# First-layer message path moved to three bf16 parts: product split on GpSimd, wider gather rows, bf16 one-hot matmuls, and a re-timed sort schedule

A Trainium2 kernel in raw Bass, reviewed for correctness before it was run.

## The reference

~~~python
import numpy as np
import jax
import jax.numpy as jnp
def _softmax(x, axis=-1):
    return jax.nn.softmax(x, axis=axis)
def _gelu(x):
    return jax.nn.gelu(x, approximate=True)
def _silu(x):
    return jax.nn.silu(x)
def _sigmoid(x):
    return jax.nn.sigmoid(x)
def _layernorm(x, axis=-1, eps=1e-05):
    m = jnp.mean(x, axis=axis, keepdims=True)
    v = jnp.var(x, axis=axis, keepdims=True)
    return (x - m) / jnp.sqrt(v + eps)
def _scatter_add(tgt, idx, src, axis=0):
    return tgt.at[idx].add(src)
def _segment_sum(src, seg, n):
    return jax.ops.segment_sum(src, seg, n)
kernel_name = 'mk_gnn_resnorm_d2_gnn_r8_ed14ac'
def setup_inputs(seed: int=0):
    np.random.seed(seed)
    _w = jnp.asarray
    def _rec_inputs():
        import jax
        import jax.numpy as jnp
        _gk = jax.random.key(seed)
        x = -0.0003713 + 1 * jax.random.normal(jax.random.fold_in(_gk, 1), (6250, 256), jnp.float32)
        _s = jax.random.randint(jax.random.fold_in(_gk, 2), (50000,), 0, 6250, jnp.int32)
        _d = jax.random.randint(jax.random.fold_in(_gk, 3), (50000,), 0, 6250, jnp.int32)
        _loop = jnp.arange(6250, dtype=jnp.int32)
        src = jnp.concatenate([_s, _d, _loop])
        dst = jnp.concatenate([_d, _s, _loop])
        _o = jnp.argsort(dst, stable=True)
        src = src[_o]
        dst = dst[_o]
        edge_type_8 = jax.random.randint(jax.random.fold_in(_gk, 12), (106250,), 0, 8, jnp.int32)
        return (x, src, dst, edge_type_8)
    x, src, dst, edge_type_8 = _rec_inputs()
    def _L0_gnn_setup():
        import jax, jax.numpy as jnp
        import numpy as np
        N_NODES = 6250
        N_EDGES = 100000
        D_IN = 256
        D_OUT = 256
        key = jax.random.key(seed)
        k1, k2, k3, k4 = jax.random.split(key, 4)
        bound = 1.0 / np.sqrt(D_IN)
        vertex_features = jax.random.normal(k1, (N_NODES, D_IN), dtype=jnp.float32)
        edge_index = jax.random.randint(k2, (2, N_EDGES), 0, N_NODES, dtype=jnp.int32)
        w0 = jax.random.uniform(k3, (D_IN, D_OUT), minval=-bound, maxval=bound, dtype=jnp.float32)
        w1 = jax.random.uniform(k4, (D_IN, D_OUT), minval=-bound, maxval=bound, dtype=jnp.float32)
        return {'vertex_features': vertex_features, 'edge_index': edge_index, 'w0': w0, 'w1': w1}
    _L0_gnn_all = _L0_gnn_setup()
    _L0_gnn_in = {k: v for k, v in _L0_gnn_all.items() if k in ('w0', 'w1')}
    del _L0_gnn_all
    def _L1_gnn_setup():
        import jax, jax.numpy as jnp
        import numpy as np
        N, E, R, H, D = (3750, 37500, 8, 8, 32)
        IN_F = 256
        NEG_SLOPE = 0.2
        key = jax.random.key(seed)
        k = jax.random.split(key, 6)
        x = jax.random.normal(k[0], (N, IN_F), dtype=jnp.float32)
        W = jax.random.normal(k[1], (R, H * D, IN_F), dtype=jnp.float32) * 0.05
        attn_src = jax.random.normal(k[2], (H, D), dtype=jnp.float32) * 0.1
        attn_dst = jax.random.normal(k[3], (H, D), dtype=jnp.float32) * 0.1
        edge_index = jax.random.randint(k[4], (2, E), 0, N, dtype=jnp.int64) if jax.config.read('jax_enable_x64') else jax.random.randint(k[4], (2, E), 0, N, dtype=jnp.int32)
        edge_type = jax.random.randint(k[5], (E,), 0, R, dtype=edge_index.dtype)
        return dict(x=x, W=W, attn_src=attn_src, attn_dst=attn_dst, edge_index=edge_index, edge_type=edge_type)
    _L1_gnn_all = _L1_gnn_setup()
    _L1_gnn_in = {k: v for k, v in _L1_gnn_all.items() if k in ('W', 'attn_src', 'attn_dst')}
    del _L1_gnn_all
    return {'x': x, 'src': src, 'dst': dst, 'edge_type_8': edge_type_8, 'L0_gnn_w0': _L0_gnn_in['w0'], 'L0_gnn_w1': _L0_gnn_in['w1'], 'L1_gnn_W': _L1_gnn_in['W'], 'L1_gnn_attn_src': _L1_gnn_in['attn_src'], 'L1_gnn_attn_dst': _L1_gnn_in['attn_dst']}
def reference(x, src, dst, edge_type_8, L0_gnn_w0, L0_gnn_w1, L1_gnn_W, L1_gnn_attn_src, L1_gnn_attn_dst):
    import jax
    import jax.numpy as jnp
    def _L0_gnn_ref(vertex_features, edge_index, w0, w1):
        import jax, jax.numpy as jnp
        import numpy as np
        N_NODES = 6250
        N_EDGES = 100000
        D_IN = 256
        D_OUT = 256
        w0_features = vertex_features @ w0
        w1_features = vertex_features @ w1
        dst, src = (edge_index[0], edge_index[1])
        messages = w1_features[src]
        neighbours = jax.ops.segment_sum(messages, dst, num_segments=vertex_features.shape[0])
        return jax.nn.relu(w0_features + neighbours)
    def _L1_gnn_ref(x, W, attn_src, attn_dst, edge_index, edge_type):
        import jax, jax.numpy as jnp
        import numpy as np
        N, E, R, H, D = (3750, 37500, 8, 8, 32)
        IN_F = 256
        NEG_SLOPE = 0.2
        n = x.shape[0]
        r = W.shape[0]
        h, d = attn_src.shape
        h_all = jnp.einsum('nf,rof->rno', x, W).reshape(r, n, h, d)
        src, dst = (edge_index[0], edge_index[1])
        h_src = h_all[edge_type, src]
        h_dst = h_all[edge_type, dst]
        scores = jnp.einsum('ehd,hd->eh', h_src, attn_src) + jnp.einsum('ehd,hd->eh', h_dst, attn_dst)
        scores = jnp.where(scores > 0, scores, NEG_SLOPE * scores)
        amax = jnp.maximum(jax.ops.segment_max(scores, dst, num_segments=n), 0.0)
        w = jnp.exp(scores - amax[dst])
        denom = jax.ops.segment_sum(w, dst, num_segments=n) + 1e-12
        w = w / denom[dst]
        msg = h_src * w[..., None]
        out = jax.ops.segment_sum(msg, dst, num_segments=n)
        return out.reshape(n, h * d)
    edge_index = jnp.stack([src, dst])
    x = _layernorm(x + _L0_gnn_ref(x, edge_index, L0_gnn_w0, L0_gnn_w1), axis=-1)
    x = _layernorm(x + _L1_gnn_ref(x, L1_gnn_W, L1_gnn_attn_src, L1_gnn_attn_dst, edge_index, edge_type_8), axis=-1)
    return x
_drawn_inputs = setup_inputs
def setup_inputs(seed=0):
    import zlib
    import numpy as np
    out = dict(_drawn_inputs(seed))
    spreads = {}
    factors = {}
    for name, (base, spread) in spreads.items():
        noise = np.random.default_rng([zlib.crc32(name.encode()), seed]).standard_normal(out[name].shape)
        drawn = base * np.exp(spread * noise) if base else spread * noise
        out[name] = jnp.asarray(drawn.astype(out[name].dtype))
    for name, factor in factors.items():
        out[name] = (out[name] * factor).astype(out[name].dtype)
    return out
~~~

## The kernel before

This version passed the check below.

Parts that the change does not touch are left out, as marked.

~~~python
from contextlib import ExitStack
import concourse.bass as bass
from concourse import mybir
P = 128
F32 = mybir.dt.float32
BF16 = mybir.dt.bfloat16
F16 = mybir.dt.float16
I32 = mybir.dt.int32
ALU = mybir.AluOpType
ACT = mybir.ActivationFunctionType
X = mybir.AxisListType.X
BIG = 1.0e30
NO_NODE = 8191.0
LN_EPS = 1e-5
DEN_EPS = 1e-12
SLOPE = 0.2
def graph_layers(nc, x, xT, src, dst, etype, w0, w1, W, WT, attn_src, attn_dst, out):
    N, D = x.shape
    E = src.shape[0]
    R = W.shape[0]
    H, HD = attn_src.shape
    DC = D // P
    NT = -(-N // P) + 1
    NT += NT % 2
    NP_ = NT * P
    ET = -(-E // P)
    TAIL = E - (ET - 1) * P
    B = P // H
    NB = -(-(ET + NT - 2) // B)
    STEPS = B * NB
    BLK = -(-STEPS // P)
    KP = BLK * P
    FULL = (ET - 1) // P
    REST = (ET - 1) - FULL * P
    RH = R * H
    AW = D + H
    KW = 2 * P + 2
    SLOTS = B + 1
    assert D == H * HD and B * H == P
    BK = NT // 2
    SPAN = 2 * P
    KR = BLK * P
    FULLR = E // KR
    PP = 2
    TBG = PP * BLK
    TB = 2 * TBG
    NBT = -(-(-(-E // KR)) // (2 * PP))
    NG2 = 2 * NBT
    HC = P // 4
    WW = (TBG * P + BK * (2 * HC - 2)) // HC
    NPAIR = -(-BK // 2)
    HIGH = 4096
    SIDES = P // HC
    COLS = -(-((E + BK * (P - 1)) // P) // 8) * 8
    NG = COLS // 4
    RING = 5
    SEL = 3
    OH = COLS // 2
    MASKED = 9
    EARLY = 6
    GOES_AT, Q_AT = 35, 40
    assert WW <= P and COLS <= KR and OH <= 512 and E <= P * KR and NP_ * 512 < 2 ** 24
    assert WW * HC < HIGH and HIGH * HIGH <= 2 ** 24 and KR < HIGH and NPAIR <= 16
    assert OH % 4 == 0 and OH <= 512 and NT - 1 - Q_AT <= NBT // 2 and 2 * NBT * PP <= P
    def dram(name, shape, dt):
        return nc.dram_tensor(name, shape, dt, kind="Internal").ap()
    edge_rows_d = dram("edge_rows_d", [KP, 4 * P], F32)
    step_tile_d = dram("step_tile_d", [KP], I32)
    y_d = dram("y_d", [NP_, D], F32)
    ha_d = dram("ha_d", [NP_ - P, R * AW], F32)
    x1_d = dram("x1_d", [NP_, D], F32)
    kl_d = dram("kl_d", [KP * H, KW], F32)
    near_d = dram("near_d", [KP * P], BF16)
    last_d = dram("last_d", [1 + KP], F32)
    first_d = dram("first_d", [KP + 1], F32)
    whole_d = dram("whole_d", [2, KP], F32)
    level_d = dram("level_d", [KP // B, 2 * H * SLOTS], F32)
    with ExitStack() as ctx:
        def sb(name, shape, dt):
            return ctx.enter_context(nc.sbuf_tensor(name, shape, dt))
        def sem(name):
            return ctx.enter_context(nc.semaphore(name))
        nodes = sb("nodes", [P, NT * AW], F32)
        RW = 25600
        region = sb("region", [P, RW], F32)
        ZW = 4864 + NT * RH
        edge_z = sb("edge_z", [P, ZW], F32)
        type_t = sb("type_t", [P, KP], F32)
        local_t = sb("local_t", [P, KP], F32)
        idx_t = sb("idx_t", [P, KP], I32)
        ident = sb("ident", [P, P], F32)
        iota_row = sb("iota_row", [P, P], F32)
        iota_n = sb("iota_n", [P, SPAN], F32)
        pick = sb("pick", [P, H * SLOTS], F32)
        ones = sb("ones", [P, 1], F32)
        part = sb("part", [P, 1], F32)
# ... lines 97 to 102 left out
        ps = ctx.enter_context(nc.psum_tensor("ps", [P, 8, 512], F32))
# ... lines 104 to 142 left out
        GA = o
# ... lines 144 to 158 left out
        halves = [view16(region, 4 * KR + 2 * P * n, 2, 2, P) for n in range(2)]
        sides = view(region, 7 * KR, NG2, 2, SIDES)
        same = [view16(region, 3 * KR + HC * TB // 2 * n, TB // 2, HC, 2) for n in range(2)]
        w_h, p_h = [view16(region, 5 * KR + KR // 2 * n, KR) for n in range(2)]
        grid_p = view16(region, 6 * KR, HC, 2)
        grid_w = view16(region, 6 * KR + HC, WW, 2)
        assert HC * TB <= KR and TB % 4 == 0 and HC + WW <= KR and COLS <= KR and 4 * P <= KR
        assert NG2 * 2 * SIDES <= KR
        q_i = view(region, 9 * KR, KR).bitcast(I32)
        w_f = view(region, 10 * KR, KR)
        masks = [view(region, GA + KR // 2 * t, KR // 2).bitcast(BF16) for t in range(NPAIR)]
        cells_i = view(region, RW - COLS, COLS).bitcast(I32)
        assert GA + NPAIR * KR // 2 <= RW - COLS
        win = [view16(region, GA, TB, WW)] + [view16(region, GA + TB * WW // 2 * n, TB // 2, WW, 2) for n in range(1, 4)]
        at = [view16(region, GA + 2 * TB * WW + TB * HC * n, 2, TB // 2, HC, 2) for n in range(3)]
        iota_h = view16(region, RW - COLS - COLS // 2, COLS)
        assert GA + 2 * TB * WW + 3 * TB * HC + KR <= RW - COLS - COLS // 2
        o = 0
        y_idx = view(edge_z, o, COLS).bitcast(I32); o += COLS
        y_local = view(edge_z, o, COLS); o += COLS
        w01 = view(edge_z, o, DC, 2 * D); o += 2 * DC * D
        x_t = [view(edge_z, o + 2 * DC * P * n, DC, 2 * P) for n in range(2)]; o += 4 * DC * P
        y_two = [view(edge_z, o + 2 * D * n, 2, D) for n in range(2)]; o += 4 * D
        misc = view(nodes, NT * D, NT * H)
        assert o <= 4864
# ... lines 184 to 214 left out
        acol = misc[:, 96:96 + 2 * DC].rearrange("p (a c) -> p a c", a=2)
        hsel = misc[:, 104:108]
        tmp4 = misc[:, 112:116]
        four_i = misc[:, 128:256].bitcast(I32)
        pt_i = misc[:, 256:257].bitcast(I32)
        blk = misc[:, 264:264 + DC * 2 * H].rearrange("p (c n) -> p c n", c=DC)
        center, minus_one = misc[:, 360:361], misc[:, 361:362]
        o = prep_end
        wT_sb = view(region, o, DC, R * D); o += DC * R * D
        x_two = [view(region, o + 2 * D * h, 2, D) for h in range(2)]; o += 4 * D
        h_out = view(region, o, R, AW); o += R * AW
        h_rows = [h_out] + [view(region, o + R * AW * n, R, AW) for n in range(2)]
        assert 2 * R * AW <= 4 * D * RING
        rows0 = [view(region, o + 4 * D * n, 4, D) for n in range(RING)]; o += 4 * D * RING
        sel0 = [view(region, o + 4 * SPAN * n, 4, SPAN) for n in range(SEL)]; o += 4 * SPAN * SEL
        assert o <= RW
        o = 2 * COLS
        xts = [view(edge_z, o + 2 * DC * P * h, 2, DC, P) for h in range(2)]; o += 4 * DC * P
        xn = [view(edge_z, o + 2 * D * h, 2, D) for h in range(2)]; o += 4 * D
        tmp = [view(edge_z, o + 2 * D * h, 2, D) for h in range(2)]; o += 4 * D
        assert o <= 4864
        b_sb = view(edge_z, 4864, NT * RH)
        w_first = view(edge_z, 4864, R - 2, DC, D)
        w_last = [view(base, 0, DC, D) for base in (type_t, idx_t.bitcast(F32))]
        w_nat = [w_first[:, r, :, :] for r in range(R - 2)] + w_last
        assert (R - 2) * DC * D <= NT * RH and DC * D <= KP
        stats = [sb(f"stats{h}", [P, 6], F32) for h in range(2)]
# ... lines 242 to 278 left out
        assert o <= 4864
        o = 0
        den = view(region, o, NT, H); o += NT * H
        rden = view(region, o, NT, H); o += NT * H
        res = [view(region, o + 2 * D * h, 2, D) for h in range(8)]; o += 16 * D
        fin = [view(region, o + D * h, D) for h in range(8)]; o += 8 * D
        minus_mean = [view(region, o + 2 * h, 2) for h in range(4)]; o += 8
        shift = [view(region, o + 2 * h, 2) for h in range(4)]; o += 8
        moments_at = [view(region, o + 4 * h, 2, 2) for h in range(4)]; o += 16
        veps_at = [view(region, o + 2 * h, 2) for h in range(4)]; o += 8
        rstd_at = [view(region, o + 2 * h, 2) for h in range(4)]; o += 8
        names = """pads_set edges_in acol_in w_in iotas setup sort_ps sort_in y_ps y_done y_kept bt_made masked counted v_made
            goes_made cells_made scans summed wp_made split_made grids_made at_made at_filled win_v win_a moved halves_made s_near s_made
            o_ps y_ready segs0 sel0_near sel0_made added0 pool_turns rows_stored firsts_made step_rows steps_stored
            tables_ps tables_out local_out lasts_io near_kept firsts_io kl_kept links_io links_made wT_in relu_made
            stats_made stats_seen aggr_made veps_made rstd_made xn_made xt_ps xts_made unit_made unit_copied h_stored jobs_made
            begun mask_made st_near st_made b_made prod_made bsel_made z_made zl_made turned sloped run_made
            hm_made lev_ps lev_in swept picked_made fore_made drop_made carry_kept peaked shifted factors fm_made fm_ps
            scaled exps w_turned w_ready aparts sel_made acc_zero msgs segs added den_made rden_made res_made sum_made
            x2_ps fin_made""".split()
        (pads_set, edges_in, acol_in, w_in, iotas, setup, sort_ps, sort_in, y_ps, y_done, y_kept, bt_made, masked,
         counted, v_made, goes_made, cells_made, scans, summed, wp_made, split_made, grids_made, at_made, at_filled, win_v, win_a, moved,
         halves_made, s_near, s_made, o_ps, y_ready, segs0, sel0_near, sel0_made, added0, pool_turns, rows_stored,
         firsts_made, step_rows, steps_stored, tables_ps, tables_out, local_out, lasts_io, near_kept, firsts_io,
         kl_kept, links_io, links_made, wT_in, relu_made, stats_made, stats_seen, aggr_made, veps_made, rstd_made,
         xn_made, xt_ps, xts_made, unit_made, unit_copied, h_stored, jobs_made, begun, mask_made, st_near, st_made,
         b_made, prod_made, bsel_made, z_made, zl_made, turned, sloped, run_made, hm_made, lev_ps, lev_in, swept,
         picked_made, fore_made, drop_made, carry_kept, peaked, shifted, factors, fm_made, fm_ps, scaled, exps,
         w_turned, w_ready, aparts, sel_made, acc_zero, msgs, segs, added, den_made, rden_made, res_made, sum_made,
         x2_ps, fin_made) = [sem(n) for n in names]
        xt_in = [sem(f"xt_in{h}") for h in range(2)]
        y_stored = [sem(f"y_stored{h}") for h in range(2)]
        x1_kept = [sem(f"x1_kept{h}") for h in range(2)]
        near_in = [sem(f"near_in{h}") for h in range(2)]
# ... lines 313 to 320 left out
        ITN = NT // 2
        assert NT % 2 == 0
        SU = {}
        PS = {"counts": 1, "v": 2, "goes": 3, "q": 4, "bucket": 5, "wab": 6}
        IN = {"v": 2, "goes": 3, "q": 5, "w_f": 6, "bucket": 8, "cells": 8, "wab": 11}
# ... lines 326 to 340 left out
        def window_ready(eng, k):
            if on_scalar(k):
                eng.wait_ge(win_a, k // 4 + 1)
            else:
                eng.wait_ge(win_v, k - k // 4)
        AT = {"pads": 0, "wab": 1, "rows": 3, "firsts": 4, "tiles": 5, "gather": 19, "local": 22, "turn": 22, "edges": 26,
              "borders": 31, "whole": 36, "links": 43}
        USED = (E + BK * (P - 1)) // P
        NU = 10 * (BK - 1) + 6
# ... lines 350 to 353 left out
        LATE = 25
# ... lines 355 to 360 left out
        def _(v):
            n = [0]
            def do(ins):
                n[0] += 1
                ins.then_inc(setup, 1)
                v.wait_ge(setup, n[0])
            v.memset(src_i, (2 * NPAIR + 2) * SPAN).then_inc(pads_set, 1)
            v.memset(dst_i, 0).then_inc(pads_set, 1)
            v.memset(minus_half[:, :], -0.5).then_inc(pads_set, 1)
# ... lines 370 to 651 left out
            def link_rows():
                NBX = KP // B
# ... lines 654 to 795 left out
            def batch(i):
# ... lines 797 to 901 left out
                if c:
# ... lines 903 to 907 left out
                    v.wait_ge(peaked, i + 3)
                    v.tensor_tensor(s_row[h], scores, peak, ALU.subtract).then_inc(shifted, 1)
            in_batches(batch)
            v.wait_ge(added, STEPS + 4)
            every = acc.rearrange("p (t n) -> p t n", n=AW)
            v.tensor_scalar(den, every[:, :, D:AW], DEN_EPS, None, ALU.add).then_inc(den_made, 1)
            v.wait_ge(den_made, 1)
            v.reciprocal(rden, den).then_inc(rden_made, 1)
# ... lines 916 to 929 left out
            def residual_stats(it):
# ... lines 931 to 933 left out
                else:
                    v.wait_ge(x2_ps, it // 2 + 1)
                v.wait_ge(aggr_made, 2 * (ITN + it))
                for h in range(2):
                    v.bn_stats(stats[h][:, :], res[it % 8][:, h, :] if par else ps[:, it // 2 % 4, h * D:(h + 1) * D]).then_inc(stats_made, 1)
                if it >= 4:
                    v.wait_ge(rstd_made, ITN + 4 * (it - 4) + 4)
                for h in range(2):
                    v.wait_ge(stats_made, 2 * (ITN + it) + h + 1)
                    v.sem_inc(stats_seen, 1)
                    v.bn_aggr(moments_at[it % 4][:, h, :], stats[h][:, :]).then_inc(aggr_made, 1)
# ... lines 945 to 953 left out
        def _(sp):
# ... lines 955 to 970 left out
                             arr[FULLR * KR:E].rearrange("(p e) -> p e", p=1)).then_inc(edges_in, 16)
            load_chunk(1)
            for a, att in enumerate((attn_src, attn_dst)):
                sp.dma_start(acol[:, a, :], att.rearrange("h d -> (h d)").rearrange("(c p) -> p c", p=P),
                             allow_slow_non_contiguous=True).then_inc(acol_in, 16)
            for it in range(ITN):
                if it == 3:
                    sp.dma_start(w_first, W[0:R - 2].rearrange("r (c p) f -> p r c f", p=P)).then_inc(w_in, 16)
                    for n in range(2):
                        sp.dma_start(w_last[n], W[R - 2 + n].rearrange("(c p) f -> p c f", p=P)).then_inc(w_in, 16)
                if it + 2 < ITN:
                    load_chunk(it + 2)
                sp.wait_ge(y_kept, 2 * it + 2)
                sp.dma_start(y_d[2 * it * P:2 * it * P + 2 * P, :].rearrange("(t p) n -> p t n", p=P),
                             y_two[it % 2]).then_inc(y_stored[it % 2], 16)
            sp.wait_ge(pads_set, 6)
            for a, arr in enumerate((dst, src, etype)):
                sp.dma_start(rows_i[:, a, 0:FULL, :],
                             arr[0:FULL * P * P].rearrange("(b p e) -> p b e", p=P, e=P)).then_inc(edges_in, 16)
                sp.dma_start(rows_i[0:REST, a, FULL, :],
                             arr[FULL * P * P:(ET - 1) * P].rearrange("(p e) -> p e", e=P)).then_inc(edges_in, 16)
                sp.dma_start(rows_i[REST:REST + 1, a, FULL, 0:TAIL],
                             arr[(ET - 1) * P:E].rearrange("(p e) -> p e", p=1)).then_inc(edges_in, 16)
            sp.dma_start(wT_sb, WT.rearrange("(c p) n -> p c n", p=P)).then_inc(wT_in, 16)
            sp.wait_ge(jobs_made, 1)
            node_regs = [sp.alloc_register(f"node_job{k}") for k in range(BK - 1)]
            sp.load(node_regs, job_row[0:1, 0:BK - 1])
# ... lines 998 to 1001 left out
            def store_step_tiles():
                sp.wait_ge(setup, SU["tiles"])
                sp.dma_start(step_tile_d.rearrange("(b p) -> p b", p=P), j_i[:, 0:BLK],
                             allow_slow_non_contiguous=True).then_inc(steps_stored, 16)
                sp.wait_ge(steps_stored, 16)
                sp.dma_start(tile_row[:, :], step_tile_d.rearrange("(a k) -> a k", a=1)).then_inc(steps_stored, 16)
            def last_edges():
                sp.wait_ge(setup, SU["lasts"])
                sp.dma_start(last_d[0:1].rearrange("(a n) -> a n", a=1), dm[0:1, 0, 0:1]).then_inc(lasts_io, 16)
                sp.dma_start(last_d[1:1 + KP].rearrange("(b p) -> p b", p=P), dm[:, :, P],
                             allow_slow_non_contiguous=True).then_inc(lasts_io, 16)
                sp.wait_ge(lasts_io, 32)
                sp.dma_start(dm[:, :, 0], last_d[0:KP].rearrange("(b p) -> p b", p=P),
                             allow_slow_non_contiguous=True).then_inc(lasts_io, 16)
                sp.wait_ge(setup, SU["near"])
                sp.dma_start(near_d.rearrange("(b p e) -> p b e", p=P, e=P), near_bf).then_inc(near_kept, 16)
            def first_steps():
                sp.wait_ge(setup, SU["firsts_kept"])
                sp.dma_start(first_d[KP:KP + 1].rearrange("(a n) -> a n", a=1), dm[0:1, 0, 0:1]).then_inc(firsts_io, 16)
                sp.dma_start(first_d[0:KP].rearrange("(b p) -> p b", p=P), kl_rows[:, :, 0],
                             allow_slow_non_contiguous=True).then_inc(firsts_io, 16)
                sp.wait_ge(firsts_io, 32)
                sp.dma_start(kl_rows[:, :, P], first_d[1:KP + 1].rearrange("(b p) -> p b", p=P),
                             allow_slow_non_contiguous=True).then_inc(firsts_io, 16)
            def store_links():
                sp.wait_ge(setup, SU["kl"])
                for n, col in enumerate((KW - 1, P + 1)):
                    sp.dma_start(whole_d[n, :].rearrange("(b p) -> p b", p=P), kl_rows[:, :, col],
                                 allow_slow_non_contiguous=True).then_inc(links_io, 16)
                sp.wait_ge(links_io, 32)
                for n in range(2):
# ... lines 1033 to 1037 left out
            def store_levels():
                sp.wait_ge(links_made, 3)
                sp.dma_start(level_d.rearrange("b n -> b n"),
                             links_x[0:KP // B, :, :, :].rearrange("p a h k -> p (a h k)")).then_inc(links_io, 16)
            def load_nodes(t):
                par = t % 2
# ... lines 1044 to 1116 left out
            sp.wait_ge(fin_made, NT - 1)
            sp.dma_start(out[(NT - 2) * P:N, :], fin[2 * ((ITN - 1) % 4)][0:N - (NT - 2) * P, :]).then_inc(stored[(ITN - 1) % 4], 16)
            for n in range(4):
                sp.wait_ge(stored[n], 32 * ((ITN + 2 - n) // 4) + (16 if n == (ITN - 1) % 4 else 0))
        @block.gpsimd
        def _(g):
# ... lines 1123 to 1126 left out
            def gather_columns(c):
                if c >= RING:
                    g.wait_ge(segs0, 4 * (c - RING) + 4)
                for u in range(4):
                    k = 4 * c + u
                    g.indirect_dma_start(rows0[c % RING][:, u, :], None, y_d,
                                         bass.IndirectOffsetOnAxis(ap=y_idx[:, k:k + 1], axis=0),
                                         bounds_check=node_bound, oob_is_err=True).then_inc(gath0[c % RING], 16)
            def gather_step_rows():
                g.wait_ge(setup, SU["tiles"])
                g.wait_ge(rows_stored, 16)
                for b in range(BLK):
                    g.indirect_dma_start(step_f[:, b, :], None, edge_rows_d,
                                         bass.IndirectOffsetOnAxis(ap=i_i[:, b:b + 1], axis=0),
                                         bounds_check=KP - 1, oob_is_err=True).then_inc(step_rows, 16)
            g.wait_ge(goes_made, 1)
            g.tensor_tensor(jumps, jumps, wd[:, 1, :].unsqueeze(1).to_broadcast([P, WW, BK]), ALU.mult).then_inc(goes_made, 1)
            for h in range(2):
                g.wait_ge(y_stored[h], 16 * ((ITN + 1 - h) // 2))
            g.wait_ge(y_ready, 1)
            def inverse_deviation(t):
                par = t % 2
                g.wait_ge(veps_made, t + 1)
                if t >= 2:
                    g.wait_ge(xn_made, 2 * t - 2)
                g.tensor_tensor(rstd[par][:, :], veps[par][:, :], minus_half[:, :], ALU.pow).then_inc(rstd_made, 1)
            for c in range(NG + LATE):
                if c < NG:
                    if 4 * c <= OH < 4 * c + 4:
# ... lines 1156 to 1164 left out
            def gather(b, s):
                for q in range(4):
                    g.wait_ge(segs, B * b + 4 * q + 4)
                    g.sem_inc(pool_turns, 1)
                    for u in range(4):
                        k = 4 * q + u
                        g.indirect_dma_start(rows[s][:, k, :], None, ha_rows,
                                             bass.IndirectOffsetOnAxis(ap=idx_t[:, B * b + k:B * b + k + 1], axis=0),
                                             bounds_check=row_bound, oob_is_err=True).then_inc(gath[s][q], 16)
            g.wait_ge(begun, 1)
            for b in range(NB):
                gather(b, b % 4)
            def finish(it):
                n = it % 4
                g.wait_ge(aggr_made, 2 * (ITN + it) + 2)
                if it >= 4:
                    g.wait_ge(fin_made, 2 * it - 6)
                g.tensor_scalar(veps_at[n], moments_at[n][:, :, 1], LN_EPS, None, ALU.add).then_inc(rstd_made, 1)
                g.tensor_scalar(minus_mean[n], moments_at[n][:, :, 0], -1.0, None, ALU.mult).then_inc(rstd_made, 1)
                g.wait_ge(rstd_made, ITN + 4 * it + 1)
                g.tensor_tensor(rstd_at[n], veps_at[n], minus_half[:, :], ALU.pow).then_inc(rstd_made, 1)
                g.wait_ge(rstd_made, ITN + 4 * it + 3)
                g.tensor_tensor(shift[n], minus_mean[n], rstd_at[n], ALU.mult).then_inc(rstd_made, 1)
            for it in range(ITN):
                finish(it)
        @block.scalar
        def _(a):
            def by_blocks(row):
                return row.rearrange("p (t b) -> p b t", b=BLK)
            def keep_products(tile):
                par, h = tile // 2 % 2, tile % 2
                a.wait_ge(y_ps, tile + 1)
                if tile >= 4 and h == 0:
                    a.wait_ge(y_stored[par], 16 * ((tile // 2 - 2) // 2 + 1))
                a.copy(y_two[par][:, h, :], ps[:, tile % 2, 0:D]).then_inc(y_kept, 1)
                a.copy(sums0[:, tile * D:(tile + 1) * D], ps[:, tile % 2, D:2 * D]).then_inc(y_done, 1)
            near_turns = [0]
            keep_products(0)
            a.wait_ge(setup, SU["midway"])
            a.wait_ge(bt_made, 1)
            for t in range(MASKED, NPAIR):
                k = t - MASKED
                if k >= 2:
                    a.wait_ge(counted, k - 1)
                a.activation(far[k % 2], bt, ACT.Abs, bias=midway[:, t:t + 1], scale=-1.0).then_inc(s_near, 1)
                near_turns[0] += 1
                a.wait_ge(s_near, near_turns[0])
                a.activation(masks[t], far[k % 2], ACT.Relu, bias=center, scale=float(2 - 2 * HIGH),
                             accum_out=cnt_all[:, t:t + 1]).then_inc(counted, 1)
                keep_products(k + 1)
            for tile in range(NPAIR - MASKED + 1, EARLY):
# ... lines 1216 to 1220 left out
            for tile in range(EARLY, Q_AT + 1):
                keep_products(tile)
                if tile == GOES_AT:
                    a.wait_ge(sort_ps, PS["goes"])
                    a.copy(goes_i[0:WW, :], ps[0:WW, 7, P:2 * P]).then_inc(sort_in, 1)
            a.copy(grid_p, iota_row[:, 0:HC].unsqueeze(2).to_broadcast([P, HC, 2])).then_inc(grids_made, 1)
            a.copy(grid_w, iota_row[:, 0:WW].unsqueeze(2).to_broadcast([P, WW, 2])).then_inc(grids_made, 1)
            a.wait_ge(sort_ps, PS["q"])
            for n, blocks in enumerate((slice(0, 4), slice(4, BLK))):
                a.activation(by_blocks(q_i)[:, blocks, :],
                             ps[:, 6 + n, 0:(blocks.stop - blocks.start) * P].rearrange("p (b t) -> p b t", t=P),
                             ACT.Relu, bias=minus_one).then_inc(sort_in, 1)
            a.wait_ge(wp_made, 2)
            a.copy(w_f, w_i).then_inc(sort_in, 1)
            a.wait_ge(sort_in, IN["w_f"])
            def windows_of(k, first, end):
                if k >= 4 and first == 0:
                    a.wait_ge(moved, k - 3)
                to = win[k % 4]
                for j in range(first, end):
                    last = a.activation(to[:, j, :], iota_row[:, 0:WW], ACT.Abs, bias=w_f[:, TB * k + j:TB * k + j + 1],
                                        scale=-1.0)
                if end == TB:
                    last.then_inc(s_near, 1)
                    near_turns[0] += 1
                    a.wait_ge(s_near, near_turns[0])
                    a.activation(to, to, ACT.Relu, bias=ones[:, 0:1], scale=-1.0).then_inc(win_a, 1)
            windows_of(0, 0, TB)
            for k in range(NBT):
                ahead = k // 4 * 4 + 4
                if ahead < NBT:
                    windows_of(ahead, TBG // 2 * (k % 4), TBG // 2 * (k % 4) + TBG // 2)
                if y_tile_at(k) is not None:
                    keep_products(y_tile_at(k))
                if k == 2:
                    a.wait_ge(sort_ps, PS["bucket"])
                    a.copy(bucket_row[0:1, 0:512], ps[0:1, 6, :]).then_inc(sort_in, 1)
                    a.copy(bucket_row[0:1, 512:KR], ps[0:1, 7, 0:KR - 512]).then_inc(sort_in, 1)
            a.wait_ge(o_ps, NBT)
            for h in range(2):
                a.activation(cells_i[:, h * OH:(h + 1) * OH], ps[:, 4 + h, 0:OH], ACT.Copy, scale=128.0).then_inc(sort_in, 1)
            a.wait_ge(y_ready, 3)
            def column_one_hots(c):
                if c >= SEL:
                    a.wait_ge(segs0, 4 * (c - SEL) + 4)
                for u in range(4):
                    last = a.activation(sel0[c % SEL][:, u, :], iota_n[:, :], ACT.Abs,
                                        bias=y_local[:, 4 * c + u:4 * c + u + 1], scale=-1.0)
                last.then_inc(sel0_near, 1)
                a.wait_ge(sel0_near, c + 1)
                a.activation(sel0[c % SEL].rearrange("p u n -> p (u n)"), sel0[c % SEL].rearrange("p u n -> p (u n)"), ACT.Relu,
                             bias=ones[:, 0:1], scale=-1.0).then_inc(sel0_made, 1)
# ... lines 1273 to 1279 left out
            def turned_tables(b):
                a.wait_ge(tables_ps, b + 1)
                cols = slice(b * P, b * P + P)
                a.copy(type_t[:, cols], ps[:, 6, 0:P])
                a.copy(idx_t[:, cols], ps[:, 6, P:2 * P]).then_inc(tables_out, 1)
            a.wait_ge(jobs_made, 1)
            table_regs = [a.alloc_register(f"table_job{k}") for k in range(BK - 1)]
            a.load(table_regs, job_row[0:1, 0:BK - 1])
            jobs = [a.snap(r, min_val=0, max_val=BK - 2) for r in table_regs] + [BK - 1]
            LONE = 2 * min(t for t in range(BK) if unit_at(t, 0) >= NG) - 1
            def copy_nodes(t):
                a.wait_ge(xt_ps, t + 1)
                a.copy(xts[t % 2], ps[:, 7, :].rearrange("p (h c n) -> p h c n", h=2, c=DC)).then_inc(xts_made, 1)
            def copy_unit(t, n, h, q):
                bank = 4 + n % 2
# ... lines 1295 to 1297 left out
                if q < 4:
                    if q == 0 and tile <= LONE:
                        a.wait_ge(h_stored, 16 * tile)
                    elif q == 0:
                        a.wait_ge(segs0, COLS)
                    a.copy(own[:, 2 * q:2 * q + 2, 0:D],
                           ps[:, bank, :].rearrange("p (r n) -> p r n", r=2)).then_inc(unit_copied, 1)
# ... lines 1305 to 1313 left out
                else:
                    a.copy(b_sb[:, ds(jobs[t] * (2 * RH) + h * RH, RH)], ps[:, bank, RH:2 * RH]).then_inc(unit_copied, 1)
            unit = 0
            for c in range(NG + LATE + 1):
# ... lines 1318 to 1392 left out
        def _(t):
# ... lines 1394 to 1398 left out
            def products(tile):
# ... lines 1400 to 1404 left out
                for c in range(DC):
                    mm = t.matmul(ps[:, tile % 2, :], lhsT=x_t[it % 2][:, c, h * P:(h + 1) * P], rhs=w01[:, c, :],
                                  start=(c == 0), stop=(c == DC - 1))
                mm.then_inc(y_ps, 1)
            for tile in range(EARLY):
                products(tile)
            t.wait_ge(counted, NPAIR - MASKED + 1)
            for n, lhsT in enumerate((earlier, batch_first, batch_past, ones[:, 0:1].to_broadcast([P, P]))):
                mm = t.matmul(ps[:, 7, BK * n:BK * n + BK], lhsT=lhsT,
                              rhs=cnt.rearrange("p t b -> p (t b)")[:, 0:BK], start=True, stop=True)
            mm.then_inc(sort_ps, 1)
            t.wait_ge(v_made, 1)
            turn_rows(v_row, 4).then_inc(sort_ps, 1)
            for tile in range(EARLY, Q_AT + 1):
                products(tile)
                if tile == GOES_AT:
                    t.wait_ge(goes_made, 3)
                    t.transpose(ps[0:WW, 7, P:2 * P], goes_row, ident[:, :]).then_inc(sort_ps, 1)
            t.wait_ge(summed, NPAIR + 2)
            t.wait_ge(sort_in, IN["goes"])
            turn_rows(q_row, 6).then_inc(sort_ps, 1)
            def move(k):
                t.wait_ge(at_filled, 2 * k + 2)
                window_ready(t, k)
                if k >= 2:
                    t.wait_ge(halves_made, k - 1)
                else:
                    t.wait_ge(sort_in, IN["v"])
                for j in range(TB):
                    mm = t.matmul(ps[0:WW, 2 + k % 2, j // TBG * 2 * HC:j // TBG * 2 * HC + 2 * HC],
                                  lhsT=win[k % 4][:, j, :] if on_scalar(k) else win[k % 4][:, j // 2, :, j % 2],
                                  rhs=at[k % 3][:, :, j // 2, :, j % 2],
                                  start=(j % TBG == 0), stop=(j % TBG == TBG - 1))
                mm.then_inc(moved, 1)
            def settle(k):
                t.wait_ge(halves_made, k + 1)
                t.wait_ge(s_made, 2 * k + 2)
                for s in range(2):
                    for n in range(2):
                        for h in range(2):
                            mm = t.matmul(ps[:, 4 + h, 0:OH], lhsT=halves[k % 2][0:WW, s, n, :],
                                          rhs=S_c[k % 2][s][0:WW, h * OH:(h + 1) * OH], start=(k == 0 and s == 0 and n == 0),
                                          stop=(k == NBT - 1 and s == 1 and n == 1))
                mm.then_inc(o_ps, 1)
            for k in range(NBT):
                move(k)
# ... lines 1451 to 1454 left out
                if k == 1:
                    t.wait_ge(setup, SU["bucket"])
                    t.wait_ge(sort_in, IN["q"])
                    for b in range(BLK):
                        mm = t.matmul(ps[0:1, 6 + b // 4, (b % 4) * P:(b % 4) * P + P], lhsT=b_f[:, b:b + 1], rhs=ident[:, :],
                                      start=True, stop=True)
                    mm.then_inc(sort_ps, 1)
            settle(NBT - 1)
            t.wait_ge(sort_in, IN["bucket"])
            t.wait_ge(y_done, NT)
            def sum_columns(c):
                t.wait_ge(gath0[c % RING], 64 * (c // RING + 1))
                t.wait_ge(sel0_made, c + 1)
                for u in range(4):
                    if c:
                        t.wait_ge(added0, 4 * (c - 1) + u + 1)
                    for h in range(2):
                        mm = t.matmul(ps[:, u, h * D:(h + 1) * D], lhsT=sel0[c % SEL][:, u, h * P:(h + 1) * P],
                                      rhs=rows0[c % RING][:, u, :], start=True, stop=True)
                    mm.then_inc(segs0, 1)
            def small_weights():
                t.wait_ge(setup, SU["blk"])
                t.wait_ge(w_in, 16 * 5)
                for fc in range(DC):
                    for r in range(R):
                        for c in range(DC):
                            mm = t.matmul(ps[:, 6, fc * 2 * RH + r * 2 * H:fc * 2 * RH + (r + 1) * 2 * H],
                                          lhsT=w_nat[r][:, c, fc * P:(fc + 1) * P], rhs=blk[:, c, :],
                                          start=(c == 0), stop=(c == DC - 1))
                mm.then_inc(sort_ps, 1)
            def first_edges():
                t.wait_ge(setup, SU["firsts"])
                t.wait_ge(sort_in, IN["wab"])
                for b in range(BLK):
                    mm = t.matmul(ps[:, 6 + b // 4, (b % 4) * P:(b % 4) * P + P], lhsT=cf[:, b:b + 1].to_broadcast([P, P]),
                                  rhs=ident[:, :], start=True, stop=True)
                mm.then_inc(firsts_made, 1)
            def turn_tables(b):
                t.wait_ge(setup, SU["local"])
# ... lines 1494 to 1499 left out
            def turn_nodes(job):
# ... lines 1501 to 1504 left out
                for h in range(2):
                    for c in range(DC):
                        mm = t.transpose(ps[:, 7, (h * DC + c) * P:(h * DC + c + 1) * P],
                                         xn[par][:, h, c * P:(c + 1) * P], ident[:, :])
                mm.then_inc(xt_ps, 1)
            def table_unit(job, n, h, q):
                par = job % 2
# ... lines 1512 to 1514 left out
                for c in range(DC):
# ... lines 1516 to 1518 left out
                    else:
                        mm = t.matmul(ps[:, 4 + n % 2, 0:2 * RH], lhsT=xts[par][:, h, c, :], rhs=wab[:, c, :],
                                      start=(c == 0), stop=(c == DC - 1))
                mm.then_inc(unit_made, 1)
            t.wait_ge(wT_in, 16)
            unit = 0
# ... lines 1525 to 1543 left out
            t.wait_ge(steps_stored, 32)
            t.wait_ge(added0, COLS)
            t.wait_ge(unit_copied, NU)
            t.wait_ge(begun, 1)
# ... lines 1548 to 1629 left out
def kernel(x, src, dst, edge_type_8, L0_gnn_w0, L0_gnn_w1, L1_gnn_W, L1_gnn_attn_src, L1_gnn_attn_dst):
# ... lines 1631 to 1644 left out
    aps = {k: nc.dram_tensor(k + "_in", a.shape, mybir.dt.from_np(a.dtype), kind="ExternalInput").ap()
           for k, a in arrays.items()}
    out = nc.dram_tensor("out", (n, d), F32, kind="ExternalOutput").ap()
# ... lines 1648 to 1651 left out
~~~

## The change

The first layer's neighbour sum used fp32 one-hot matmuls over gathered fp32 rows. Each product row `y` is now stored as three bf16 parts (high, middle and low remainder) packed into 384 words. The one-hot selectors are bf16, and three accumulating bf16 matmuls rebuild the fp32 sum at the faster PE rate. ScalarE writes the high part from PSUM, GpSimd makes the two remainders, and SP stores the packed words. `GOES_AT`, `Q_AT` and the place of the `jumps` multiply are re-timed to suit.

~~~diff
--- before.py
+++ after.py
@@ -57,17 +57,19 @@
     SEL = 3
     OH = COLS // 2
     MASKED = 9
     EARLY = 6
-    GOES_AT, Q_AT = 35, 40
+    GOES_AT, Q_AT = 33, 36
+    JUMPS_AT = 8
+    YW = 3 * D // 2
     assert WW <= P and COLS <= KR and OH <= 512 and E <= P * KR and NP_ * 512 < 2 ** 24
     assert WW * HC < HIGH and HIGH * HIGH <= 2 ** 24 and KR < HIGH and NPAIR <= 16
     assert OH % 4 == 0 and OH <= 512 and NT - 1 - Q_AT <= NBT // 2 and 2 * NBT * PP <= P
     def dram(name, shape, dt):
         return nc.dram_tensor(name, shape, dt, kind="Internal").ap()
     edge_rows_d = dram("edge_rows_d", [KP, 4 * P], F32)
     step_tile_d = dram("step_tile_d", [KP], I32)
-    y_d = dram("y_d", [NP_, D], F32)
+    y_d = dram("y_d", [NP_, YW], F32)
     ha_d = dram("ha_d", [NP_ - P, R * AW], F32)
     x1_d = dram("x1_d", [NP_, D], F32)
     kl_d = dram("kl_d", [KP * H, KW], F32)
     near_d = dram("near_d", [KP * P], BF16)
@@ -80,9 +82,9 @@
             return ctx.enter_context(nc.sbuf_tensor(name, shape, dt))
         def sem(name):
             return ctx.enter_context(nc.semaphore(name))
         nodes = sb("nodes", [P, NT * AW], F32)
-        RW = 25600
+        RW = 25888
         region = sb("region", [P, RW], F32)
         ZW = 4864 + NT * RH
         edge_z = sb("edge_z", [P, ZW], F32)
         type_t = sb("type_t", [P, KP], F32)
@@ -167,8 +169,11 @@
         q_i = view(region, 9 * KR, KR).bitcast(I32)
         w_f = view(region, 10 * KR, KR)
         masks = [view(region, GA + KR // 2 * t, KR // 2).bitcast(BF16) for t in range(NPAIR)]
         cells_i = view(region, RW - COLS, COLS).bitcast(I32)
+        y_words = [view(local_t, 0, 2, YW), view(region, RW - COLS, 2, YW)]
+        y_parts = [w.bitcast(BF16).rearrange("p t (k n) -> p t k n", k=3) for w in y_words]
+        assert 2 * YW <= COLS and 2 * YW <= KP
         assert GA + NPAIR * KR // 2 <= RW - COLS
         win = [view16(region, GA, TB, WW)] + [view16(region, GA + TB * WW // 2 * n, TB // 2, WW, 2) for n in range(1, 4)]
         at = [view16(region, GA + 2 * TB * WW + TB * HC * n, 2, TB // 2, HC, 2) for n in range(3)]
         iota_h = view16(region, RW - COLS - COLS // 2, COLS)
@@ -223,11 +228,13 @@
         wT_sb = view(region, o, DC, R * D); o += DC * R * D
         x_two = [view(region, o + 2 * D * h, 2, D) for h in range(2)]; o += 4 * D
         h_out = view(region, o, R, AW); o += R * AW
         h_rows = [h_out] + [view(region, o + R * AW * n, R, AW) for n in range(2)]
-        assert 2 * R * AW <= 4 * D * RING
-        rows0 = [view(region, o + 4 * D * n, 4, D) for n in range(RING)]; o += 4 * D * RING
-        sel0 = [view(region, o + 4 * SPAN * n, 4, SPAN) for n in range(SEL)]; o += 4 * SPAN * SEL
+        assert 2 * R * AW <= 4 * YW * RING
+        rows0 = [view(region, o + 4 * YW * n, 4, YW) for n in range(RING)]; o += 4 * YW * RING
+        parts0 = [w.bitcast(BF16).rearrange("p u (k n) -> p u k n", k=3) for w in rows0]
+        sel0 = [view(region, o + 2 * SPAN * n, 2 * SPAN).bitcast(BF16).rearrange("p (u n) -> p u n", u=4) for n in range(SEL)]
+        o += 2 * SPAN * SEL
         assert o <= RW
         o = 2 * COLS
         xts = [view(edge_z, o + 2 * DC * P * h, 2, DC, P) for h in range(2)]; o += 4 * DC * P
         xn = [view(edge_z, o + 2 * D * h, 2, D) for h in range(2)]; o += 4 * D
@@ -287,18 +294,18 @@
         moments_at = [view(region, o + 4 * h, 2, 2) for h in range(4)]; o += 16
         veps_at = [view(region, o + 2 * h, 2) for h in range(4)]; o += 8
         rstd_at = [view(region, o + 2 * h, 2) for h in range(4)]; o += 8
         names = """pads_set edges_in acol_in w_in iotas setup sort_ps sort_in y_ps y_done y_kept bt_made masked counted v_made
-            goes_made cells_made scans summed wp_made split_made grids_made at_made at_filled win_v win_a moved halves_made s_near s_made
+            goes_made y_split scans summed wp_made split_made grids_made at_made at_filled win_v win_a moved halves_made s_near s_made
             o_ps y_ready segs0 sel0_near sel0_made added0 pool_turns rows_stored firsts_made step_rows steps_stored
             tables_ps tables_out local_out lasts_io near_kept firsts_io kl_kept links_io links_made wT_in relu_made
             stats_made stats_seen aggr_made veps_made rstd_made xn_made xt_ps xts_made unit_made unit_copied h_stored jobs_made
             begun mask_made st_near st_made b_made prod_made bsel_made z_made zl_made turned sloped run_made
             hm_made lev_ps lev_in swept picked_made fore_made drop_made carry_kept peaked shifted factors fm_made fm_ps
             scaled exps w_turned w_ready aparts sel_made acc_zero msgs segs added den_made rden_made res_made sum_made
             x2_ps fin_made""".split()
         (pads_set, edges_in, acol_in, w_in, iotas, setup, sort_ps, sort_in, y_ps, y_done, y_kept, bt_made, masked,
-         counted, v_made, goes_made, cells_made, scans, summed, wp_made, split_made, grids_made, at_made, at_filled, win_v, win_a, moved,
+         counted, v_made, goes_made, y_split, scans, summed, wp_made, split_made, grids_made, at_made, at_filled, win_v, win_a, moved,
          halves_made, s_near, s_made, o_ps, y_ready, segs0, sel0_near, sel0_made, added0, pool_turns, rows_stored,
          firsts_made, step_rows, steps_stored, tables_ps, tables_out, local_out, lasts_io, near_kept, firsts_io,
          kl_kept, links_io, links_made, wT_in, relu_made, stats_made, stats_seen, aggr_made, veps_made, rstd_made,
          xn_made, xt_ps, xts_made, unit_made, unit_copied, h_stored, jobs_made, begun, mask_made, st_near, st_made,
@@ -979,11 +986,11 @@
                     for n in range(2):
                         sp.dma_start(w_last[n], W[R - 2 + n].rearrange("(c p) f -> p c f", p=P)).then_inc(w_in, 16)
                 if it + 2 < ITN:
                     load_chunk(it + 2)
-                sp.wait_ge(y_kept, 2 * it + 2)
+                sp.wait_ge(y_split, 3 * it + 3)
                 sp.dma_start(y_d[2 * it * P:2 * it * P + 2 * P, :].rearrange("(t p) n -> p t n", p=P),
-                             y_two[it % 2]).then_inc(y_stored[it % 2], 16)
+                             y_words[it % 2]).then_inc(y_stored[it % 2], 16)
             sp.wait_ge(pads_set, 6)
             for a, arr in enumerate((dst, src, etype)):
                 sp.dma_start(rows_i[:, a, 0:FULL, :],
                              arr[0:FULL * P * P].rearrange("(b p e) -> p b e", p=P, e=P)).then_inc(edges_in, 16)
@@ -1138,10 +1145,22 @@
                 for b in range(BLK):
                     g.indirect_dma_start(step_f[:, b, :], None, edge_rows_d,
                                          bass.IndirectOffsetOnAxis(ap=i_i[:, b:b + 1], axis=0),
                                          bounds_check=KP - 1, oob_is_err=True).then_inc(step_rows, 16)
-            g.wait_ge(goes_made, 1)
-            g.tensor_tensor(jumps, jumps, wd[:, 1, :].unsqueeze(1).to_broadcast([P, WW, BK]), ALU.mult).then_inc(goes_made, 1)
+            def split(it):
+                y, parts = y_two[it % 2], y_parts[it % 2]
+                g.wait_ge(y_kept, 4 * it + 4)
+                g.tensor_tensor(y, y, parts[:, :, 0, :], ALU.subtract).then_inc(y_split, 1)
+                g.wait_ge(y_split, 3 * it + 1)
+                g.tensor_copy(parts[:, :, 1, :], y).then_inc(y_split, 1)
+                g.wait_ge(y_split, 3 * it + 2)
+                g.tensor_tensor(parts[:, :, 2, :], y, parts[:, :, 1, :], ALU.subtract).then_inc(y_split, 1)
+            for it in range(ITN):
+                if it == JUMPS_AT:
+                    g.wait_ge(goes_made, 1)
+                    g.tensor_tensor(jumps, jumps, wd[:, 1, :].unsqueeze(1).to_broadcast([P, WW, BK]),
+                                    ALU.mult).then_inc(goes_made, 1)
+                split(it)
             for h in range(2):
                 g.wait_ge(y_stored[h], 16 * ((ITN + 1 - h) // 2))
             g.wait_ge(y_ready, 1)
             def inverse_deviation(t):
@@ -1194,10 +1213,12 @@
             def keep_products(tile):
                 par, h = tile // 2 % 2, tile % 2
                 a.wait_ge(y_ps, tile + 1)
                 if tile >= 4 and h == 0:
+                    a.wait_ge(y_split, 3 * (tile // 2) - 3)
                     a.wait_ge(y_stored[par], 16 * ((tile // 2 - 2) // 2 + 1))
                 a.copy(y_two[par][:, h, :], ps[:, tile % 2, 0:D]).then_inc(y_kept, 1)
+                a.copy(y_parts[par][:, h, 0, :], ps[:, tile % 2, 0:D]).then_inc(y_kept, 1)
                 a.copy(sums0[:, tile * D:(tile + 1) * D], ps[:, tile % 2, D:2 * D]).then_inc(y_done, 1)
             near_turns = [0]
             keep_products(0)
             a.wait_ge(setup, SU["midway"])
@@ -1256,8 +1277,9 @@
                     a.wait_ge(sort_ps, PS["bucket"])
                     a.copy(bucket_row[0:1, 0:512], ps[0:1, 6, :]).then_inc(sort_in, 1)
                     a.copy(bucket_row[0:1, 512:KR], ps[0:1, 7, 0:KR - 512]).then_inc(sort_in, 1)
             a.wait_ge(o_ps, NBT)
+            a.wait_ge(y_stored[1], 16 * (ITN // 2))
             for h in range(2):
                 a.activation(cells_i[:, h * OH:(h + 1) * OH], ps[:, 4 + h, 0:OH], ACT.Copy, scale=128.0).then_inc(sort_in, 1)
             a.wait_ge(y_ready, 3)
             def column_one_hots(c):
@@ -1468,10 +1490,11 @@
                 for u in range(4):
                     if c:
                         t.wait_ge(added0, 4 * (c - 1) + u + 1)
                     for h in range(2):
-                        mm = t.matmul(ps[:, u, h * D:(h + 1) * D], lhsT=sel0[c % SEL][:, u, h * P:(h + 1) * P],
-                                      rhs=rows0[c % RING][:, u, :], start=True, stop=True)
+                        for k in range(3):
+                            mm = t.matmul(ps[:, u, h * D:(h + 1) * D], lhsT=sel0[c % SEL][:, u, h * P:(h + 1) * P],
+                                          rhs=parts0[c % RING][:, u, k, :], start=(k == 0), stop=(k == 2))
                     mm.then_inc(segs0, 1)
             def small_weights():
                 t.wait_ge(setup, SU["blk"])
                 t.wait_ge(w_in, 16 * 5)
~~~

## The check

The check is the build for the chip, then a run in the instruction-level simulator with its race detector on. The run must end, and the outputs must be finite and agree with the reference within bounds. The ways it can end:

A. it passes
B. a data race: two accesses to the same memory (SBUF, PSUM or DRAM) that nothing orders, a PSUM bank conflict among them
C. a semaphore race: a wait that different increments can meet, or an increment or clear that is not ordered with a wait and can change what the wait sees
D. deadlock or hang: instructions wait on each other for ever, whether the build finds the cycle, the simulator stops, or the run times out
E. NaN or inf turns up in an output or on the way
F. wrong values: finite, but they differ from the reference by more than the check allows
G. a read of memory that was never written or still holds another tile's data, or an access out of bounds
H. the build refuses the kernel: no space, an operand or instruction that the hardware rules do not allow, or a check of the builder such as low-precision accumulation
I. the chip stops the program with an error

## The review, before the run

Constants: NT=50, ITN=25, KR=KP=896, COLS=856, OH=428, NG=214, NBT=30, YW=384.

**Split ring.**
- `keep_products` adds two to `y_kept` per tile, so `y_kept, 4 * it + 4` covers both tiles of a pair.
- GpSimd adds three to `y_split` per pair and waits on its own earlier step before each dependent one. SP's `3 * it + 3` therefore sees all three parts.
- On reuse, ScalarE waits for `3 * (tile // 2) - 3`, which is splits 0..it-2, and for the store of it-2. GpSimd's later writes to parts 1 and 2 follow through `y_kept`.
- Only one store per `y_stored[par]` is in flight. The final counts are 13 and 12 stores, matching the GpSimd waits and ScalarE's `16 * (ITN // 2)`.

**Deadlock.**
- GpSimd stops before split 8 until `goes_made` reaches 1. Splits 0..7 need only tiles 0..15.
- ScalarE can then run to tile 19 and SP can load through chunk 10.
- The `v` transpose precedes tile 6 on PE, so `goes_made` should not need a blocked tile. GOES_AT=33 comes well after the multiply.
- In the window phase 13 tiles remain, and the assert allows 15. No cycle found.

**Gather and PSUM.**
- `rows0` takes 1536 words per slot. `gath0` (64 per use) and `segs0` (4 per column group) are unchanged.
- The three matmuls for one half of a bank finish before the other half's `start`. The PSUM page says a start clears the bank's written bits but not its data, so the completed half survives.
- Both operands are bf16 and PSUM is fp32.

**Numerics.**
- Three bf16 parts carry fp32's 24 significant bits.
- Distances up to 255 are exact in bf16. Larger integers never round below 1, so the one-hots stay exact if `y_local` is integral.
- A packed fp32 word takes its exponent from a finite bf16 half, so it is never NaN. All 768 words per pair are written.

**Space.**
- The column phase grows by 2560 and shrinks by 1536 words, a net 1024. RW rises by 288, or 1152 bytes per partition.
- The visible large buffers total about 202 kB, against roughly 208 KiB usable by the SBUF page. The unseen small tensors should fit.

**Aliases, the least trusted place.**
- `y_words[0]` borrows `local_t`. Its known writer comes at column 24, after `segs0`, hence after the gathers and GpSimd's `y_stored` waits. An earlier hidden use would break this; `w_last` avoiding `local_t` in favour of a bitcast `idx_t` is a mild warning.
- `y_words[1]` occupies the `cells_i` span. ScalarE's new `y_stored[1]` wait protects the overwrite. Masks, `win`, `at` and `iota_h` are asserted to end below it. The place of `jumps` is not visible.
- If RW was raised to the minimum, `sel0` ends at RW. Then `sel0[2]` covers the second half of `cells_i`, where the old layout could reach only about its first 120 columns.
- ScalarE starts the selectors after `a.wait_ge(y_ready, 3)`. That is safe if count 3 means all of `y_local` is made, as with two index halves and then one local pass. If count 3 covers only the first half, VectorE still reads `cells_i` while `sel0[2]` is written, which is a race. The visible text does not settle this; the single wait before the loop favours the safe reading.
- `h_rows` overlays `rows0` only after `segs0, COLS`, as before.

**Build.** `cells_made` leaves the name list, and no visible line uses it. The bitcasts are over contiguous innermost dimensions.

Every visible count closes. The remaining doubt is memory reuse against lines not shown.

Chances: A 64, B 16, C 2, D 5, E 1, F 4, G 3, H 4, I 1.

Forecast: A.

## The result

The version passed the check. It also gave the right result on a Trainium2 chip.

## An earlier try

An earlier version of this change failed with a data race:

~~~text
RaceCondition: Single-core race (core 0)
WRITE(region) without proper synchronization with prior op READ(region) which is Pool instruction #78, but this WRITE is only synchronized with Pool instructions through #77.
Prior Instruction I-25683 :  PL TensorTensor wait:S[y_kept]>=96 out=[dt.float32@edge_z_set+4272:[[8064, 128], [1, 512]]] in=[dt.float32@edge_z_set+4272:[[8064, 128], [1, 512]], dt.bfloat16@region_set+49488:[[51200, 128], [768, 2], [1, 256]]] op=AluOpType.subtract  update:S[y_split]++1
Current Instruction I-28905 : ACT Activation wait:S[o_ps]>=30 out=[dt.int32@region_set+24744:[[25600, 128], [1, 428]]] in=[dt.float32@ps_set+2048:[[4096, 128], [1, 428]], 0, 128, 0] func=ActivationFunctionType.Copy  update:S[sort_in]++1
~~~

From that version to this one:

~~~diff
--- before.py
+++ after.py
@@ -77,19 +77,19 @@
     first_d = dram("first_d", [KP + 1], F32)
     whole_d = dram("whole_d", [2, KP], F32)
     level_d = dram("level_d", [KP // B, 2 * H * SLOTS], F32)
     with ExitStack() as ctx:
         def sb(name, shape, dt):
             return ctx.enter_context(nc.sbuf_tensor(name, shape, dt))
         def sem(name):
             return ctx.enter_context(nc.semaphore(name))
         nodes = sb("nodes", [P, NT * AW], F32)
-        RW = 25600
+        RW = 25888
         region = sb("region", [P, RW], F32)
         ZW = 4864 + NT * RH
         edge_z = sb("edge_z", [P, ZW], F32)
         type_t = sb("type_t", [P, KP], F32)
         local_t = sb("local_t", [P, KP], F32)
         idx_t = sb("idx_t", [P, KP], I32)
         ident = sb("ident", [P, P], F32)
         iota_row = sb("iota_row", [P, P], F32)
         iota_n = sb("iota_n", [P, SPAN], F32)
@@ -221,20 +221,19 @@
         hsel = misc[:, 104:108]
         tmp4 = misc[:, 112:116]
         four_i = misc[:, 128:256].bitcast(I32)
         pt_i = misc[:, 256:257].bitcast(I32)
         blk = misc[:, 264:264 + DC * 2 * H].rearrange("p (c n) -> p c n", c=DC)
         center, minus_one = misc[:, 360:361], misc[:, 361:362]
         o = prep_end
         wT_sb = view(region, o, DC, R * D); o += DC * R * D
         x_two = [view(region, o + 2 * D * h, 2, D) for h in range(2)]; o += 4 * D
-        h_out = view(region, 4 * KP, R, AW)
-        assert R * AW <= 3 * KP
+        h_out = view(region, o, R, AW); o += R * AW
         h_rows = [h_out] + [view(region, o + R * AW * n, R, AW) for n in range(2)]
         assert 2 * R * AW <= 4 * YW * RING
         rows0 = [view(region, o + 4 * YW * n, 4, YW) for n in range(RING)]; o += 4 * YW * RING
         parts0 = [w.bitcast(BF16).rearrange("p u (k n) -> p u k n", k=3) for w in rows0]
         sel0 = [view(region, o + 2 * SPAN * n, 2 * SPAN).bitcast(BF16).rearrange("p (u n) -> p u n", u=4) for n in range(SEL)]
         o += 2 * SPAN * SEL
         assert o <= RW
         o = 2 * COLS
         xts = [view(edge_z, o + 2 * DC * P * h, 2, DC, P) for h in range(2)]; o += 4 * DC * P
@@ -1273,18 +1272,19 @@
                 if ahead < NBT:
                     windows_of(ahead, TBG // 2 * (k % 4), TBG // 2 * (k % 4) + TBG // 2)
                 if y_tile_at(k) is not None:
                     keep_products(y_tile_at(k))
                 if k == 2:
                     a.wait_ge(sort_ps, PS["bucket"])
                     a.copy(bucket_row[0:1, 0:512], ps[0:1, 6, :]).then_inc(sort_in, 1)
                     a.copy(bucket_row[0:1, 512:KR], ps[0:1, 7, 0:KR - 512]).then_inc(sort_in, 1)
             a.wait_ge(o_ps, NBT)
+            a.wait_ge(y_stored[1], 16 * (ITN // 2))
             for h in range(2):
                 a.activation(cells_i[:, h * OH:(h + 1) * OH], ps[:, 4 + h, 0:OH], ACT.Copy, scale=128.0).then_inc(sort_in, 1)
             a.wait_ge(y_ready, 3)
             def column_one_hots(c):
                 if c >= SEL:
                     a.wait_ge(segs0, 4 * (c - SEL) + 4)
                 for u in range(4):
                     last = a.activation(sel0[c % SEL][:, u, :], iota_n[:, :], ACT.Abs,
                                         bias=y_local[:, 4 * c + u:4 * c + u + 1], scale=-1.0)
~~~

## Which parts matter

Each of these was run through the same check:

- the change without its part at lines 1142 to 1200 (from `g.wait_ge(goes_made, 1)`) of the kernel before: deadlocked ("DeadlockException: Deadlock detected! / simulate(): machine quiescent with 13 timeline(s) still parked — deadlock: /   core 0 I-215: parked on SemWait { wait: SyncWait { sync_type: semaphore, id: 107, ant_name: Some("sort_in"), wait_mode: sem_ge_imm, wait_value: Some(2), wait_reg: None }, receive_overhead_ns: 7 }")
- the change without its part at lines 1260 to 1473 (from `for h in range(2):`) of the kernel before: was refused by the build ("AssertionError: matmul output free dimension mismatch: expected 384 (rhs free dimension), but got 256 /   line 1669, in kernel: graph_layers(nc, out=out, **aps) /   line 1413, in graph_layers: @block.tensor")

## Why

**Overwrite of `y_words[1]` by `cells_i`.** `y_words[1]` and `cells_i` both start at `RW - COLS`. The earlier try shows what this costs. It had `RW = 25600`, so both began at word 24744, the address in its report. The named Pool subtract waits on `y_kept >= 96`, which is `4 * it + 4` at it = 23, the last odd pair.

ScalarE's ring wait could not cover that read. Its last reuse is pair 24, where `a.wait_ge(y_split, 3 * (tile // 2) - 3)` asks for 69, the splits through it = 22. That fits "only synchronized with Pool instructions through #77". No pair 25 exists to wait for split 23.

The new line `a.wait_ge(y_stored[1], 16 * (ITN // 2))` asks for 192, which is twelve odd stores, the last at it = 23. SP issues that store only after `sp.wait_ge(y_split, 3 * it + 3)`, which is 72. So the chain Pool, SP, ScalarE covers Pool's accesses and the DMA's read. A count of 176 would stop at it = 21 and bring the race back (not run).

**Split ring.** Each tile adds two to `y_kept`, and each pair adds three to `y_split`. Leaving out the part that holds `split`, together with ScalarE's new lines in `keep_products`, deadlocked. In code order, SP waits for `y_split` of 3 before its first store, and nothing raises `y_split`. ScalarE reaches `keep_products(4)`, its k = 3 trip in the mask loop, and there waits for `y_stored[0]` to reach 16, which that store would supply. The printed timeline is parked on `sort_in` at 2. Its engine and the missing increment are not shown, so the link from ScalarE to it is inference.

By count the ring's `y_split` wait is already implied by the `y_stored[par]` wait beside it; dropping it alone was not run.

**Place of the multiply.** Pool runs the `jumps` multiply before split 8, after splits that need tiles 0 to 15. PE's wait `t.wait_ge(goes_made, 3)` follows `products(33)`, and ScalarE waits for its result after `keep_products(33)`. With `JUMPS_AT = 18`, Pool would first need tiles 34 and 35, which ScalarE keeps only after that wait. If the third `goes_made` depends on the multiply, the three engines would wait in a circle (not run).

**Accumulation.** The loop is `h` outside and `k` inside, with `start=(k == 0), stop=(k == 2)`. Both halves lie in bank `u`. The PSUM page of the Trainium skill says a start clears the written bits of the whole bank and keeps the data. The first half is complete by then. With the loops swapped, the second half's start would clear the first half's bits, and the first half's next matmul would overwrite its high part (not run).

**Row width.** The store, the gather rows and the matmul views must change together. Leaving out the part with the three-part matmul was refused with "expected 384 (rhs free dimension), but got 256". That part also holds the `y_stored[1]` wait, so this run says nothing about the wait.

**Numerics.** ScalarE rounds the product to bf16, and Pool takes two remainders, waiting on its own `y_split` between steps. Three bf16 parts hold about 24 significant bits. The pass agrees.

**Not settled.** Between the tries `h_out` also moved back to its own range and `RW` grew by 288. No run shows whether the earlier place of `h_out` was faulty. The ordering of `sel0` against readers of `cells_i`, and of `local_t`'s later tenant, rests on the race detector's silence and partly on lines left out.

## On a chip

The Trainium skill's GPSIMD page says consecutive Pool instructions are no barrier between cores, so a Pool instruction that reads partitions another core wrote needs a wait. The split steps read the same partitions they write, so each core reads its own; the code's `y_split` waits order the dependent steps in any case. The version is reported to give the right result on a Trainium2 chip. Nothing shown speaks to its speed there.

## The review in hindsight

The forecast was right. The step that decided it was: "`y_words[1]` occupies the `cells_i` span. ScalarE's new `y_stored[1]` wait protects the overwrite." Together with "13 and 12 stores" and "SP's `3 * it + 3` therefore sees all three parts", it contains the whole chain that the earlier try lacked.

The review did not say why the ring waits alone fall short. ScalarE's last one asks for 69, one pair before the last odd split. Working that out would have shown that the ring waits alone do not order the overwrite.

One check was thin. "GOES_AT=33 comes well after the multiply" gives no bound. Counting ScalarE's tiles before its wait at 33 shows that splits through 16 are free of it, so by count a `JUMPS_AT` up to 17 avoids that circle (not run).

Its least trusted place, `sel0[2]` against `cells_i`, showed no race. It marked this as undecided from the visible text, which was fair.

## What to carry to other kernels

When a ring buffer borrows memory that gets another tenant later, find the last use of each slot. The ring's own reuse waits stop one round short of it, so check what orders the new tenant after the final use, counted with real trip numbers. When one engine's work is inserted between a producer and a store, follow the chain through that engine, since every later wait on the store now depends on it. When several accumulation groups share a PSUM bank and quadrant, finish one before the next one's start.
